# A change to a kernel

A Trainium2 kernel in raw Bass. Each change is traced through the code before it is run; then its result is given, and at the end why.

## The inputs

The reference program's inputs, by name, type and shape:

~~~text
L0_attn_x: float32 [2, 1024, 512]
L0_attn_wq: float32 [512, 4096]
L0_attn_wk: float32 [512, 1024]
L0_attn_wv: float32 [512, 1024]
L0_attn_wo: float32 [4096, 512]
L0_ffn_w12: float32 [1024, 512]
L0_ffn_b12: float32 [1024]
L0_ffn_w3: float32 [512, 512]
L0_ffn_b3: float32 [512]
L0_c: float32 [2, 512]
L0_wmod: float32 [512, 3072]
~~~

## The kernel

This version passes the check below. Parts that the changes do not touch are left out, as marked.

~~~python
from contextlib import ExitStack
import concourse.bass as bass
from concourse import mybir
P = 128
F32 = mybir.dt.float32
F32R = mybir.dt.float32r
U8 = mybir.dt.uint8
ALU = mybir.AluOpType
ACT = mybir.ActivationFunctionType
AX = mybir.AxisListType
EPS = 1e-5
MIN_GATE = 0.25
LOWEST = -3.4028234663852886e38
class Frame:
# ... lines 15 to 19 left out
    def wait(self, sem, per, k):
        if self.regs is None:
            if per * self.s + k > 0:
                self.eng.wait_ge(sem, per * self.s + k)
# ... lines 24 to 28 left out
        self.eng.wait_ge(sem, reg)
# ... lines 30 to 35 left out
def adaln_block(nc, x, wq, wk, wv, wo, w12, b12, w3, b3, cond, wmod, cos, sin, x1_spill, out):
    B, SEQ, D = x.shape
    DH = cos.shape[0]
    NKV = wk.shape[1] // DH
    G = wq.shape[1] // DH // NKV
    M = w3.shape[0]
    KT = D // P
# ... lines 43 to 46 left out
    assert (B, NT, KT, G, DH, M, D) == (2, 8, 4, 4, 128, 512, 512)
    STEPS = B * NKV
    with ExitStack() as ctx:
        def sb(name, shape, dt):
            return ctx.enter_context(nc.sbuf_tensor(name, shape, dt))
        def sem(name):
            return ctx.enter_context(nc.semaphore(name))
        base = {}
        def sbr(name, shape, dt):
            base[name] = nc.sbuf_base
            return sb(name, shape, dt)
        def over(name, region, offset, shape, dt):
            return nc.alloc_sbuf_tensor_at(name, shape, dt, offset=base[region] + offset)
        hT = sb("hT", [P, 2, KT, SEQ], F32R)
        wp = sb("wp", [P, 2, 6, 512], F32R)
        wos = sb("wos", [P, 2, G, D], F32R)
        qT = [sbr(f"qT{i}", [P, 2, G, CT], F32R) for i in range(2)]
        kv = sb("kv", [P, 2, 2, SEQ], F32R)
        y = sbr("y", [P, NT, D], F32)
        tab = sbr("tab", [P, 2, SEQ], F32)
        bc = sb("bc", [P, 3, B, D], F32)
        st = sb("st", [P, 5, 512], F32)
# ... lines 69 to 79 stand in the diff
        modT = sb("modT", [P, 4, KT, B], F32)
        b12T = sb("b12T", [P, 8], F32)
        cT = sb("cT", [P, 2, B, KT], F32)
        csil = sb("csil", [P, KT, B], F32)
        half = sb("half", [P, 1], F32)
        stat = sb("stat", [P, 2, 6], F32)
        mv = sb("mv", [P, 2, 4], F32)
        mx = sb("mx", [P, 2, G], F32)
        nb = sb("nb", [P, 2, G], F32)
        sums = sb("sums", [P, 2, G], F32)
# ... lines 90 to 98 stand in the diff
        pS = ctx.enter_context(nc.psum_tensor("pS", [P, 1024], F32))
# ... lines 100 to 106 stand in the diff
        (u_scores, u_own, u_merge, u_max, u_nbias, u_exp, u_rsum, u_norm, u_trans, u_phi, u_plo, u_mask, u_av,
         u_ohi, u_olo, u_op, u_y) = (sem(n) for n in (
             "u_scores", "u_own", "u_merge", "u_max", "u_nbias", "u_exp", "u_rsum", "u_norm", "u_trans", "u_phi",
             "u_plo", "u_mask", "u_av", "u_ohi", "u_olo", "u_op", "u_y"))
        j_pe, j_act, j_done = sem("j_pe"), sem("j_act"), sem("j_done")
        v_turn, v_half = sem("v_turn"), sem("v_half")
        r_cos, r_sin, r_sum, r_hi = sem("r_cos"), sem("r_sin"), sem("r_sum"), sem("r_hi")
        w_in = [sem(f"w_in{i}") for i in range(5)]
        w_hi, w_lo = sem("w_hi"), sem("w_lo")
        x_in = [sem(f"x_in{i}") for i in range(2)]
        l_stat, l_var, l_rstd, l_norm, l_hi = (sem(n) for n in ("l_stat", "l_var", "l_rstd", "l_norm", "l_hi"))
        s_gated, s_fin, s_zero = sem("s_gated"), sem("s_fin"), sem("s_zero")
        s_spill = [sem(f"s_spill{i}") for i in range(NT)]
        x1_in = [sem(f"x1_in{i}") for i in range(2)]
        f_pe, f_silu, f_x4, f_hi, f_lo, f_out, f_gated, f_res, f_resb = (sem(n) for n in (
# ... lines 122 to 129 stand in the diff
        PER_J, PER_U, PER_W, PER_R, PER_V = 12, NT, 10, 10, 2
        def jbase(b):
            return 14 + 8 * b
        def batch_of(s0):
            return s0 // NKV
        LN0, LN_TILES = 14, 8
        FFN_JOB = jbase(1) + PER_J * STEPS - 6
        xseq = [("ln", t) for t in range(NT)]
        xseq += [("fin", 0), ("fin", 1), ("ln", 8), ("ln", 9), ("ln", 10), ("ln", 11), ("fin", 2), ("fin", 3),
# ... lines 139 to 144 left out
        def ln_job(L):
            if L < 4:
                return L
            if L < 8:
                return 6 + L
            t7 = jbase(0) + PER_J * 7 + 6
            if L < 12:
                return t7 + L - 8
            if L < 16:
                return t7 + 10 + L - 12
            if L < 20:
                return FFN_JOB + 12 + L - 16
            return FFN_JOB + 16 + L - 20
# ... lines 158 to 172 left out
        def weight_pieces(u):
            if u == 2:
                return [(6 + h, (wos[:, 0, h], wos[:, 1, h])) for h in range(G)]
            slots = {3: (0, 1, 2), 4: (3, 4), 5: (5,)}[u]
            return [(10 + i, (wp[:, 0, i, :], wp[:, 1, i, :])) for i in slots]
        @block.tensor
        def _(pe):
# ... lines 180 to 183 left out
            def trans(f, u):
# ... lines 185 to 187 left out
                for h in range(G):
                    last = nc.tensor.transpose(pTr[:, h * P:(h + 1) * P], pr[:, u % 2, h, :], ident[:])
                last.then_inc(u_trans, 1)
            def scores(f, u, b):
                t = u % NT
                f.wait(j_done, PER_J, jbase(b) - 1 + (6 if t >= CH else 0) + PER_J * (u // NT))
# ... lines 194 to 198 left out
                for h in range(G):
                    last = mm3(pS[:, h * 256 + lo:(h + 1) * 256], q[:, 0, h, qs], q[:, 1, h, qs],
                               kv[:, 0, 0, ks], kv[:, 1, 0, ks], True, True)
                last.then_inc(u_scores, 1)
            def p_times_v(f, u, b):
                t = u % NT
                f.wait(u_mask, PER_U, u + 1)
                f.wait(j_done, PER_J, jbase(b) + (6 if t >= CH else 0) + PER_J * (u // NT))
                for own in ((1, 0) if t else (0,)):
                    tt = t - own
                    v_hi, v_lo = (kv[:, i, 1, tt * P:(tt + 1) * P] for i in range(2))
                    last = mm3(pAv[:], v_hi, v_lo, pm[:, own, 0].rearrange("p h q -> p (h q)"),
                               pm[:, own, 1].rearrange("p h q -> p (h q)"), own == 1 or t == 0, own == 0)
                last.then_inc(u_av, 1)
            def out_proj(f, u):
# ... lines 214 to 216 left out
                for h in range(G):
                    last = mm3(pOp[:], oT[:, 0, h], oT[:, 1, h], wos[:, 0, h], wos[:, 1, h], h == 0, h == G - 1)
                last.then_inc(u_op, 1)
            def bank_free(f, per, j, r=None):
                f.wait(j_act, per, j - 1)
                if r is None:
                    f.wait(j_done, per, j - 1)
                else:
                    f.wait(r_cos, PER_R, r)
            def project(f, name, ch, j, w, r=None):
# ... lines 227 to 230 left out
                for k in range(KT):
                    last = mm3(o[:], wp[:, 0, i, k * P:(k + 1) * P], wp[:, 1, i, k * P:(k + 1) * P],
                               hT[:, 0, k, ch * CT:(ch + 1) * CT], hT[:, 1, k, ch * CT:(ch + 1) * CT],
                               k == 0, k == KT - 1)
                last.then_inc(j_pe, 1)
            def turn_v(f, j):
                f.wait(j_act, PER_J, j + 1)
                f.wait(j_done, PER_J, j - 5)
                for t in range(CH):
                    last = nc.tensor.transpose(pXx[:, t * P:(t + 1) * P], rB[:, j % 3, t * P:(t + 1) * P], ident[:])
                last.then_inc(v_turn, 1)
            def ln_transpose(L):
                j = ln_job(L)
                f0 = Frame(pe, 0)
                bank_free(f0, 0, j)
                pe.wait_ge(l_norm, L + 1)
                for k in range(KT):
                    last = nc.tensor.transpose(pP[j % 2][:, k * P:(k + 1) * P], xh[:, L % 2, k * P:(k + 1) * P],
                                               ident[:])
                last.then_inc(j_pe, 1)
            def weight_transpose(i):
                j = FFN_JOB + i
                W = 10 * STEPS + i
                bank_free(Frame(pe, 0), 0, j)
                pe.wait_ge(w_in[W % 5], 16 * (W // 5 + 1))
                for k in range(KT):
                    last = nc.tensor.transpose(pP[j % 2][:, k * P:(k + 1) * P], st[:, W % 5, k * P:(k + 1) * P],
                                               ident[:])
                last.then_inc(j_pe, 1)
            def slot_jobs(f, u, b):
                js, second = u // NT, u % NT >= CH
                for name in JOBS_OF_U[u % CH]:
                    project(f, name, 0 if second else 1,
                            jbase(b) + (6 if second else 0) + PER_J * js + SLOT[name],
                            10 * (js + second) + SLOT[name] + 1,
                            PER_R * js + (10 if second else 5) + SLOT[name] - 1 if SLOT[name] >= 2 else None)
# ... lines 267 to 270 left out
            def unit_step(f, u, b, jobs, late=lambda: None, prev=True, prev2=True):
                scores(f, u, b)
                if prev2:
                    p_times_v(f, u - 2, b if u >= 2 else b - 1)
                if prev:
                    trans(f, u - 1)
                jobs()
                if prev2:
                    out_proj(f, u - 2)
                late()
# ... lines 281 to 286 stand in the diff
                last.then_inc(s_row, 1)
            def mod_columns(kind, copied):
                for i in range(2):
# ... lines 290 to 296 stand in the diff
            nc.tensor.transpose(pXx[:, 0:B * KT], c8[:], ident[0:B * KT, 0:B * KT]).then_inc(s_cT, 1)
            ln_transpose(0)
            ln_transpose(1)
            pe.wait_ge(s_cdve, 3)
            mod_row(0)
            mod_row(1)
            mod_columns(0, 1)
            ln_transpose(2)
            ln_transpose(3)
            pe.wait_ge(j_done, 4)
            f0 = Frame(pe, 0)
            for name in SLOT:
                project(f0, name, 0, 4 + SLOT[name], SLOT[name] + 1, SLOT[name] - 1 if SLOT[name] >= 2 else None)
            mod_row(2)
            turn_v(f0, 9)
            ln_transpose(4)
            mod_row(3)
            ln_transpose(5)
            mod_row(4)
# ... lines 316 to 336 stand in the diff
                        unit_step(f, u, b, lambda: slot_jobs(f, u, b), lambda: slot_late(f, u, b))
                f = Frame(pe, s0 + NKV - 1)
                for u in range(2, CH):
                    unit_step(f, u, b, lambda: slot_jobs(f, u, b), lambda: slot_late(f, u, b))
                for u in range(CH, NT):
                    def jobs():
                        if b == 0:
                            t7 = jbase(0) + PER_J * 7 + 10
# ... lines 345 to 347 left out
                            if u == 5:
                                pe.wait_ge(j_done, ln_job(11) + 1)
# ... lines 350 to 362 left out
                    unit_step(f, u, b, jobs, late)
            def ff_up(c, mp):
                i = 4 * c + mp
                if mp == 0:
                    pe.wait_ge(j_done, ln_job(16 + 4 * c + 3) + 1)
# ... lines 368 to 370 left out
                banks = [pS[:, 0:512], pS[:, 512:1024]] if i % 2 == 0 else [pTr[:], pAv[:]]
                q = qT[c % 2]
                for part in range(2):
                    m = mp + 4 * part
                    for k in range(KT):
                        last = mm3(banks[part], hT[:, 0, k, m * P:(m + 1) * P], hT[:, 1, k, m * P:(m + 1) * P],
                                   q[:, 0, k, :], q[:, 1, k, :], k == 0, k == KT - 1)
                last.then_inc(f_pe, 1)
            def x4_of(c):
                return wos if c % 2 == 0 else kv[:].rearrange("p i a (m t) -> p i (a m) t", m=2)
            def ff_down(c, t):
# ... lines 382 to 385 left out
                o = [pOp, pXx][i % 2]
                x4 = x4_of(c)
                for m in range(4):
                    last = mm3(o[:], x4[:, 0, m, t * P:(t + 1) * P], x4[:, 1, m, t * P:(t + 1) * P],
                               wp[:, 0, m, :], wp[:, 1, m, :], m == 0, m == 3)
                last.then_inc(f_out, 1)
            fl = Frame(pe, STEPS)
            pe.wait_ge(j_done, FFN_JOB + 12)
# ... lines 394 to 413 left out
        def _(act):
            def split_weight(f, dst, W, slot):
                f.wait(w_in[slot], 32, 16 * (W // 5 + 1))
                nc.scalar.copy(dst, st[:, slot, :]).then_inc(w_hi, 1)
            def result_hi(f, u):
                f.wait(u_av, PER_U, u + 1)
                nc.scalar.copy(oT[:, 0].rearrange("p h q -> p (h q)"), pAv[:]).then_inc(u_ohi, 1)
            def p_hi(f, u):
                f.wait(u_trans, PER_U, u + 1)
                f.wait(u_mask, PER_U, u)
                nc.scalar.copy(pT[:, 0].rearrange("p h q -> p (h q)"), pTr[:]).then_inc(u_phi, 1)
# ... lines 425 to 429 left out
            def exps(f, u):
                f.wait(u_nbias, PER_U, u + 1)
                f.wait(u_norm, PER_U, u - 1)
                for h in range(G):
                    last = nc.scalar.activation(pr[:, u % 2, h, :], pr[:, u % 2, h, :], ACT.Exp,
                                                bias=nb[:, u % 2, h:h + 1], scale=SCALE,
                                                accum_out=sums[:, u % 2, h:h + 1])
                last.then_inc(u_exp, 1)
            def swap(f, j):
                f.wait(j_pe, PER_J, j + 1)
                f.wait(j_done, PER_J, j - 2)
                r = j % 3
                nc.scalar.copy(rB[0:64, r, :], pP[j % 2][64:128, :])
                nc.scalar.copy(rB[64:128, r, :], pP[j % 2][0:64, :]).then_inc(j_act, 1)
            def rope_hi(f, name, ch, j, r):
                f.wait(r_sum, PER_R, r)
                dst = kv[:, 0, 0, ch * CT:(ch + 1) * CT] if name == "K" else qT[ch][:, 0, SLOT[name] - 1, :]
                nc.scalar.copy(dst, rA[:, j % 3, :]).then_inc(r_hi, 1)
            def v_copy(f, j):
                f.wait(j_pe, PER_J, j + 1)
                f.wait(j_done, PER_J, j - 2)
                nc.scalar.copy(rB[:, j % 3, :], pP[j % 2][:]).then_inc(j_act, 1)
            def v_hi(f, ch, v):
                f.wait(v_turn, PER_V, v)
                nc.scalar.copy(kv[:, 0, 1, ch * CT:(ch + 1) * CT], pXx[:]).then_inc(v_half, 1)
            def jobs_act(f, u, b, js=0):
                t = u % NT
                a = t < CH
                ch = 1 if a else 0
                jb = jbase(b) + (0 if a else 6) + PER_J * js
                rb = (5 if a else 10) + PER_R * js
                def sw(n):
                    swap(f, jb + SLOT[n])
                def hi(n):
                    rope_hi(f, n, ch, jb + SLOT[n], rb + SLOT[n] + 1)
                if t % CH == 0:
                    sw("K"), sw("Q0")
                elif t % CH == 1:
                    hi("K"), hi("Q0"), sw("Q1")
                elif t % CH == 2:
                    hi("Q1"), sw("Q2"), sw("Q3")
                else:
                    hi("Q2"), hi("Q3"), v_copy(f, jb + 5), v_hi(f, ch, PER_V * js + (2 if a else 3))
            def ln_act(L):
                j = ln_job(L)
# ... lines 475 to 477 left out
                if j >= 3:
                    act.wait_ge(j_done, j - 2)
                for k in range(KT):
                    last = nc.scalar.activation(rA[:, j % 3, k * P:(k + 1) * P], pP[j % 2][:, k * P:(k + 1) * P],
                                                ACT.Identity, bias=modT[:, kind, k, b:b + 1],
                                                scale=modT[:, kind + 1, k, b:b + 1])
                last.then_inc(j_act, 1)
                act.wait_ge(j_act, j + 1)
                nc.scalar.copy(ln_dst(L, 0), rA[:, j % 3, :].rearrange("p (k t) -> p k t", k=KT)).then_inc(l_hi, 1)
            def weight_tr_act(i):
                j = FFN_JOB + i
                act.wait_ge(j_pe, j + 1)
                dst = hT[:, 0, :, i * P:(i + 1) * P] if i < 8 else wp[:, 0, 0:4, (i - 8) * P:(i - 7) * P]
                last = nc.scalar.copy(dst, pP[j % 2][:].rearrange("p (k t) -> p k t", k=KT))
                last.then_inc(j_act, 1)
            def splits(f, u, b):
                for k, dst in weight_pieces(u):
                    if k >= 10:
                        f.wait(j_pe, PER_J, jbase(b) + k - 10 + 1)
                    split_weight(f, dst[0], k, k % 5)
            def unit_step(f, u, b, jobs, prev=True, prev2=True, split=True):
                own_tile(f, u)
                if u == 2:
                    splits(f, u, b)
                if prev2:
                    result_hi(f, u - 2)
                if prev:
                    p_hi(f, u - 1)
                exps(f, u)
                jobs()
                if split and u in (3, 4, 5):
                    splits(f, u, b)
            act.dma_start(c8[:], cond.rearrange("b (k p) -> (b k) p", p=P)).then_inc(s_small, 16)
# ... lines 511 to 532 stand in the diff
            split_weight(f0, wp[:, 0, 0, :], 0, 0)
# ... lines 534 to 541 stand in the diff
                    swap(f0, j)
                if name not in ("K",):
                    prev_name = list(SLOT)[SLOT[name] - 1]
                    rope_hi(f0, prev_name, 0, j - 1, SLOT[prev_name] + 1)
                if name == "V":
                    v_copy(f0, j)
                    v_hi(f0, 0, 1)
            for L in range(4, 7):
                ln_act(L)
            act.wait_ge(s_mod, 1)
# ... lines 552 to 566 stand in the diff
                        unit_step(f, u, b, lambda: jobs_act(f, u, b, js=u // NT))
                f = Frame(act, s0 + NKV - 1)
                for u in range(2, NT):
                    def jobs():
                        if u < CH:
                            jobs_act(f, u, b)
                        elif b == 0:
                            t7 = jbase(0) + PER_J * 7 + 10
                            r7 = 10 * 7 + 10
# ... lines 576 to 594 left out
                        else:
                            act.wait_ge(s_modT, 2)
                            for L in range(16, 20):
                                ln_act(L)
                    unit_step(f, u, b, jobs, split=b == 0)
# ... lines 600 to 603 left out
            def ff_act(c, mp):
# ... lines 605 to 608 left out
                bank = pS[:, 0:512] if i % 2 == 0 else pTr[:]
                nc.scalar.activation(pr[:, i % 2].rearrange("p h q -> p (h q)"), bank, ACT.Silu,
                                     bias=b12T[:, mp:mp + 1]).then_inc(f_silu, 1)
# ... lines 612 to 617 left out
                nc.scalar.copy(x4[:, 0, mp, :], rB[:, i % 3, :]).then_inc(f_hi, 1)
# ... lines 619 to 624 left out
        def _(dve):
            def result_lo(f, u):
                f.wait(u_ohi, PER_U, u + 1)
                nc.vector.tensor_tensor(oT[:, 1].rearrange("p h q -> p (h q)"), pAv[:],
                                        oT[:, 0].rearrange("p h q -> p (h q)"), ALU.subtract).then_inc(u_olo, 1)
            def p_lo(f, u):
                f.wait(u_phi, PER_U, u + 1)
                nc.vector.tensor_tensor(pT[:, 1].rearrange("p h q -> p (h q)"), pTr[:],
                                        pT[:, 0].rearrange("p h q -> p (h q)"), ALU.subtract).then_inc(u_plo, 1)
# ... lines 634 to 650 left out
            def rope_cos(f, ch, j):
                f.wait(j_act, PER_J, j + 1)
                f.wait(j_done, PER_J, j - 2)
                nc.vector.tensor_tensor(rA[:, j % 3, :], pP[j % 2][:], tab[:, 0, ch * CT:(ch + 1) * CT],
                                        ALU.mult).then_inc(r_cos, 1)
# ... lines 656 to 660 left out
            def rope_lo(f, name, ch, j, r):
# ... lines 662 to 664 left out
                nc.vector.tensor_tensor(dst, rA[:, j % 3, :], hi, ALU.subtract).then_inc(j_done, 1)
            def v_lo(f, ch, v):
                f.wait(v_half, PER_V, v)
                nc.vector.tensor_tensor(kv[:, 1, 1, ch * CT:(ch + 1) * CT], pXx[:],
                                        kv[:, 0, 1, ch * CT:(ch + 1) * CT], ALU.subtract).then_inc(j_done, 1)
            def add_y(f, u, b):
# ... lines 671 to 673 left out
                nc.vector.tensor_tensor(y[:, t, :], y[:, t, :], pOp[:], ALU.add).then_inc(u_y, 1)
            def finish(f, u, b):
                t = u % NT
                f.wait(u_y, PER_U, u + 2)
                nc.vector.tensor_tensor(y[:, t, :], y[:, t, :], bc[:, 0, b, :], ALU.mult).then_inc(s_gated, 1)
# ... lines 679 to 682 left out
            def jobs_dve(f, u, b, mid, js=0):
                t = u % NT
                a = t < CH
                ch = 1 if a else 0
                jb = jbase(b) + (0 if a else 6) + PER_J * js
                rb = (5 if a else 10) + PER_R * js
                def cos_(n):
                    rope_cos(f, ch, jb + SLOT[n])
                def sum_(n):
                    rope_sum(f, jb + SLOT[n], rb + SLOT[n] + 1)
                def lo(n):
                    rope_lo(f, n, ch, jb + SLOT[n], rb + SLOT[n] + 1)
                if t % CH == 0:
                    mid(), cos_("K"), cos_("Q0")
                elif t % CH == 1:
                    sum_("K"), sum_("Q0"), mid(), lo("K"), lo("Q0"), cos_("Q1")
                elif t % CH == 2:
                    sum_("Q1"), mid(), lo("Q1"), cos_("Q2"), cos_("Q3")
                else:
                    sum_("Q2"), sum_("Q3"), mid(), lo("Q2"), lo("Q3")
# ... lines 703 to 706 left out
            def ln_norm(L):
# ... lines 708 to 717 left out
                if L >= 2:
                    dve.wait_ge(j_pe, ln_job(L - 2) + 1)
                last = nc.vector.tensor_scalar(xh[:, L % 2, :], src, mv[:, L % 2, 0:1], mv[:, L % 2, 3:4],
                                               ALU.subtract, ALU.mult)
                last.then_inc(l_norm, 1)
            def ln_lo(L):
                j = ln_job(L)
                dve.wait_ge(l_hi, L + 1)
                nc.vector.tensor_tensor(ln_dst(L, 1), rA[:, j % 3, :].rearrange("p (k t) -> p k t", k=KT),
                                        ln_dst(L, 0), ALU.subtract).then_inc(j_done, 1)
# ... lines 728 to 733 left out
            def weight_tr_lo(i):
                j = FFN_JOB + i
                dve.wait_ge(j_act, j + 1)
                dst, hi = ((hT[:, a, :, i * P:(i + 1) * P] if i < 8 else wp[:, a, 0:4, (i - 8) * P:(i - 7) * P])
                           for a in (1, 0))
                nc.vector.tensor_tensor(dst, pP[j % 2][:].rearrange("p (k t) -> p k t", k=KT), hi, ALU.subtract
                                        ).then_inc(j_done, 1)
            def split_weight(f, dst, W, slot):
                f.wait(w_hi, PER_W, W + 1)
                nc.vector.tensor_tensor(dst[1], st[:, slot, :], dst[0], ALU.subtract).then_inc(w_lo, 1)
            def splits(f, u):
                for k, dst in weight_pieces(u):
                    split_weight(f, dst, k, k % 5)
            def unit_step(f, u, b, jobs, late=lambda: None, prev=True, prev2=True, fin=False, split=True):
                merge(f, u)
                if u == 2:
                    splits(f, u)
                if prev2:
                    result_lo(f, u - 2)
                if prev:
                    p_lo(f, u - 1)
                jobs(lambda: recip(f, u))
                if split and u in (3, 4, 5):
                    splits(f, u)
                if prev2:
                    b2 = b if u >= 2 else b - 1
                    add_y(f, u - 2, b2)
                    if fin:
                        finish(f, u - 2, b2)
                late()
            dve.wait_ge(s_cact, 1)
            nc.vector.tensor_scalar(cT[:, 0], cT[:, 0], 1.0, None, ALU.add).then_inc(s_cdve, 1)
            dve.wait_ge(s_cdve, 1)
            nc.vector.reciprocal(cT[:, 1], cT[:, 0]).then_inc(s_cdve, 1)
            dve.wait_ge(s_cdve, 2)
            nc.vector.tensor_tensor(csil[:].rearrange("p k b -> p b k"),
# ... lines 770 to 776 stand in the diff
            def mod_out(kind):
                nc.vector.tensor_copy(modT[:, kind], pXx[:, 8 * kind:8 * kind + 8].rearrange(
                    "p (k b) -> p k b", k=KT))
                return nc.vector.tensor_scalar(modT[:, kind + 1], pXx[:, 8 * kind + 8:8 * kind + 16].rearrange(
# ... lines 781 to 792 stand in the diff
                if i:
                    rope_lo(f0, names[i - 1], 0, 3 + i, i)
                rope_sum(f0, 4 + i, i + 1)
                if i in (1, 2):
                    ln_norm(3 + i)
            rope_lo(f0, "Q3", 0, 8, 5)
            v_lo(f0, 0, 1)
            def gate_row(gate):
# ... lines 801 to 825 stand in the diff
                        unit_step(f, u, b, lambda mid: jobs_dve(f, u, b, mid, js=u // NT),
                                  lambda: late_dve(f, u, u // NT))
                f = Frame(dve, s0 + NKV - 1)
                for u in range(2, NT):
                    def jobs(mid):
                        if u < CH:
                            jobs_dve(f, u, b, mid)
                        elif b == 0:
                            t7 = jbase(0) + PER_J * 7 + 10
                            r7 = 10 * 7 + 10
                            fz = Frame(dve, 0)
                            if u == 4:
                                mid()
                                ln_group([8, 9, 10, 11])
                            if u == 5:
                                mid(), rope_cos(fz, 0, t7), rope_cos(fz, 0, t7 + 1)
                            if u == 6:
                                rope_sum(fz, t7, r7 + 1), rope_sum(fz, t7 + 1, r7 + 2), mid()
                                rope_lo(fz, "K", 0, t7, r7 + 1), rope_lo(fz, "Q0", 0, t7 + 1, r7 + 2)
                                rope_cos(fz, 0, t7 + 2), rope_cos(fz, 0, t7 + 3)
                            if u == 7:
                                rope_sum(fz, t7 + 2, r7 + 3), rope_sum(fz, t7 + 3, r7 + 4), mid()
# ... lines 848 to 850 left out
                        elif u < 7:
                            mid()
                            for i in range(4 * (u - 4), 4 * (u - 3)):
                                weight_tr_lo(i)
                        else:
                            mid()
# ... lines 857 to 864 left out
                    unit_step(f, u, b, jobs, late, fin=True, split=b == 0)
# ... lines 866 to 873 left out
            def ff_x4(c, mp):
# ... lines 875 to 879 left out
                bank = pS[:, 512:1024] if i % 2 == 0 else pAv[:]
                nc.vector.scalar_tensor_tensor(out=rB[:, i % 3, :], in0=bank, scalar=b12T[:, 4 + mp:5 + mp],
                                               in1=pr[:, i % 2].rearrange("p h q -> p (h q)"), op0=ALU.add,
                                               op1=ALU.mult).then_inc(f_x4, 1)
# ... lines 884 to 912 left out
        def _(pool):
            def mask(f, u):
# ... lines 915 to 917 left out
                for own in ((0, 1) if u % NT else (0,)):
                    for part in range(2):
                        sign, op = (1, ALU.is_ge) if own == 0 else (-1, ALU.is_gt)
                        last = nc.gpsimd.affine_select(out=pm[:, own, part], in_=pT[:, part], compare_op=op,
                                                       fill=0.0, base=0, pattern=[[0, G], [sign, P]],
                                                       channel_multiplier=-sign)
                last.then_inc(u_mask, 1)
            def normalise(f, u):
                f.wait(u_rsum, PER_U, u + 1)
                nc.gpsimd.tensor_tensor(pr[:, u % 2], pr[:, u % 2],
                                        rs[:, u % 2, :].unsqueeze(2).to_broadcast([P, G, P]), ALU.mult
                                        ).then_inc(u_norm, 1)
            def rope_sin(f, ch, j):
                f.wait(j_act, PER_J, j + 1)
                nc.gpsimd.tensor_tensor(rB[:, j % 3, :], rB[:, j % 3, :], tab[:, 1, ch * CT:(ch + 1) * CT],
                                        ALU.mult).then_inc(r_sin, 1)
# ... lines 934 to 942 left out
            def unit_step(f, u, b, jobs, prev=True):
                if prev:
                    mask(f, u - 1)
                normalise(f, u)
                jobs()
# ... lines 948 to 953 left out
            def residual_bias(i):
                pool.wait_ge(l_norm, 16 + i + 1)
                pool.wait_ge(s_bc, 6)
                nc.gpsimd.tensor_tensor(x1_tile(i), x1_tile(i), bc[:, 2, i // NT, :], ALU.add).then_inc(f_resb, 1)
            pool.memset(ident[:], 0.0).then_inc(s_const, 1)
            pool.memset(rA[:, 2, 0:P], 1.0).then_inc(s_const, 1)
            pool.memset(lowest[:], LOWEST)
            pool.memset(half[:], -0.5)
            pool.wait_ge(s_const, 2)
            nc.gpsimd.affine_select(out=ident[:], in_=ident[:], compare_op=ALU.not_equal, fill=1.0, base=0,
                                    pattern=[[-1, P]], channel_multiplier=1).then_inc(s_const, 1)
            nc.gpsimd.affine_select(out=rA[:, 2, 0:P], in_=rA[:, 2, 0:P], compare_op=ALU.is_gt, fill=0.0, base=0,
                                    pattern=[[1, P]], channel_multiplier=-1).then_inc(s_const, 1)
            pool.wait_ge(s_const, 4)
# ... lines 968 to 974 stand in the diff
                    ln_rstd(j - 1)
            ln_rstd(6)
            ln_rstd(7)
            pool.wait_ge(s_row, 4)
            pool.memset(y[:, 0:NT // 2], 0.0).then_inc(u_y, 1)
            pool.memset(y[:, NT // 2:NT], 0.0).then_inc(s_zero, 1)
            regs = loop_registers(pool, "pool", (PER_J, PER_U))
            for b in range(B):
                s0 = b * NKV
                f = Frame(pool, s0)
                for u in range(2):
                    unit_step(f, u, b, lambda: jobs_pool(f, u, b), prev=s0 > 0 or u > 0)
# ... lines 987 to 993 left out
                with nc.gpsimd.Fori(s0, s0 + NKV - 1) as s:
                    f = Frame(pool, s, regs, s0)
                    for u in range(2, NT + 2):
                        unit_step(f, u, b, lambda: jobs_pool(f, u, b, js=u // NT))
                f = Frame(pool, s0 + NKV - 1)
                for u in range(2, NT):
# ... lines 1000 to 1017 left out
                    unit_step(f, u, b, jobs)
# ... lines 1019 to 1039 left out
        def _(sp):
            def load_piece(f, W, src):
                slot = W % 5
                f.wait(w_lo, PER_W, W - 4)
                f.stand()
                sp.dma_start(st[:, slot, :] if src.shape[-1] == 512 and len(src.shape) == 2 else
                             st[:, slot, :].rearrange("p (k n) -> p k n", k=KT), src).then_inc(w_in[slot], 16)
            def column_piece(w, col):
                return w.rearrange("(k p) n -> p k n", p=P)[:, :, bass.ds(col, DH)]
            def load_wo(f, g):
                for h in range(G):
                    load_piece(f, 6 + h, wo[bass.ds(g * (G * DH) + h * DH, DH), :])
            def load_proj(f, g, W):
                load_piece(f, W, column_piece(wk, g * DH))
                for h in range(G):
                    load_piece(f, W + 1 + h, column_piece(wq, g * (G * DH) + h * DH))
                load_piece(f, W + 5, column_piece(wv, g * DH))
            def load_x(i):
                kind, t = xseq[i]
                if i >= 2:
                    before, tb = xseq[i - 2]
                    sp.wait_ge(l_norm if before == "ln" else s_fin, tb + 1)
                sp.dma_start(xin[:, i % 2, :], x[t // NT, (t % NT) * P:(t % NT + 1) * P, :]
                             ).then_inc(x_in[i % 2], 16)
            for i in range(4):
                load_x(i)
            f0 = Frame(sp, 0)
# ... lines 1067 to 1074 stand in the diff
                s0 = b * NKV
                with nc.sync.Fori(s0, s0 + NKV - 1) as s:
                    f = Frame(sp, s, regs, s0)
                    load_wo(f, s - s0)
                    load_proj(f, s - s0 + 1, 10)
                f = Frame(sp, s0 + NKV - 1)
                load_wo(f, NKV - 1)
                if b == 0:
                    load_proj(f, 0, 10)
                    for i in range(10, xpos[("fin", 9)] + 1):
                        load_x(i)
            for i in range(12):
                W = 10 * STEPS + i
                if W - 5 >= 10 * STEPS:
                    sp.wait_ge(j_pe, FFN_JOB + i - 5 + 1)
                else:
                    sp.wait_ge(w_lo, W - 4)
                sp.dma_start(st[:, W % 5, :], w12[i * P:(i + 1) * P, :] if i < 8 else
                             w3[(i - 8) * P:(i - 7) * P, :]).then_inc(w_in[W % 5], 16)
                for tile in {3: (10, 11), 7: (12,), 11: (13,)}.get(i, ()):
                    load_x(xpos[("fin", tile)])
            sp.wait_ge(j_done, jbase(1) + PER_J * (STEPS - 1) + 5)
            for t in range(4):
                sp.wait_ge(s_spill[t], 16)
            sp.dma_start(x1a[:], x1_spill[0:CT, :].rearrange("(t p) d -> p t d", p=P)
                         ).then_inc(x1_in[0], 16)
            for tile in (14, 15):
                load_x(xpos[("fin", tile)])
            for t in range(4, 8):
                sp.wait_ge(s_spill[t], 16)
            sp.wait_ge(u_av, PER_U * STEPS)
            sp.dma_start(x1b[:], x1_spill[CT:2 * CT, :].rearrange("(t p) d -> p t d", p=P)).then_inc(x1_in[1], 16)
            for i in range(2 * NT):
                sp.wait_ge(f_res, i + 1)
                sp.dma_start(out[i // NT, (i % NT) * P:(i % NT + 1) * P, :], st[:, i % 5, :]
                             ).then_inc(s_store[i % 5], 16)
            for i in range(5):
                sp.wait_ge(s_store[i], 16 * ((2 * NT - i + 4) // 5))
_INS = ["L0_attn_x", "L0_attn_wq", "L0_attn_wk", "L0_attn_wv", "L0_attn_wo", "L0_ffn_w12", "L0_ffn_b12", "L0_ffn_w3",
        "L0_ffn_b3", "L0_c", "L0_wmod"]
def kernel(**inputs):
# ... lines 1116 to 1130 left out
    take("rope_cos", _np.concatenate([_np.cos(angle), _np.cos(angle)]).astype(_np.float32))
    take("rope_sin", _np.concatenate([-_np.sin(angle), _np.sin(angle)]).astype(_np.float32))
# ... lines 1133 to 1137 left out
~~~

## The check

Each version is built for the chip and then run in the instruction-level simulator with its race detector on. The run must end, and the outputs must be finite and agree with the reference within bounds. A version can fail by a data race, a semaphore race, a deadlock, NaN or inf, wrong values, a read of memory that it has not written, or a refusal by the build. The simulator fills memory that was never written with NaN and refuses most reads of bytes that still belong to an earlier tile.

## Change 1, to the kernel above

~~~diff
--- before.py
+++ after.py
@@ -69,11 +69,11 @@
         rA = sb("rA", [P, 3, 512], F32)
         rB = sb("rB", [P, 3, 512], F32)
         pr = sb("pr", [P, 2, G, P], F32)
-        pT = sb("pT", [P, 2, G, P], F32R)
+        pT = sbr("pT", [P, 2, G, P], F32R)
         pm = sbr("pm", [P, 2, 2, G, P], F32R)
-        oT = sb("oT", [P, 2, G, P], F32R)
+        oT = sbr("oT", [P, 2, G, P], F32R)
         xin = sb("xin", [P, 2, D], F32)
-        xh = sb("xh", [P, 2, D], F32)
+        xh = sbr("xh", [P, 2, D], F32)
         ident = sb("ident", [P, P], F32)
         lowest = sb("lowest", [P, P], F32)
         older = sb("older", [P, P], U8)
@@ -90,9 +90,10 @@
         rs = sb("rs", [P, 2, G], F32)
         wm = [over(f"wm{i}", r, o, [P, KT, 512], F32) for i, (r, o) in enumerate(
             [("qT0", 0), ("qT0", 8192), ("y", 0), ("qT1", 0), ("qT1", 8192), ("y", 8192)])]
-        grow = over("grow", "pm", 0, [B, 2, D], F32)
-        gmag = over("gmag", "pm", 4096, [B, D], F32)
-        sel = over("sel", "pm", 6144, [B, B, P], F32)
+        grow = over("grow", "oT", 0, [B, 2, D], F32)
+        crow = over("crow", "pT", 0, [B, 2, D], F32)
+        gmag = over("gmag", "pm", 0, [B, D], F32)
+        sel = over("sel", "xh", 0, [B, B, P], F32)
         c8 = over("c8", "pm", 7168, [B * KT, P], F32)
         x1a = over("x1a", "tab", 0, [P, CH, D], F32)
         x1b = over("x1b", "pm", 0, [P, CH, D], F32)
@@ -100,7 +101,7 @@
         pTr, pAv, pOp, pXx, pP0, pP1 = (ctx.enter_context(nc.psum_tensor(n, [P, 512], F32))
                                         for n in ("pTr", "pAv", "pOp", "pXx", "pP0", "pP1"))
         pP = [pP0, pP1]
-        s_const, s_tab, s_small = sem("s_const"), sem("s_tab"), sem("s_small")
+        s_const, s_tab, s_b3, s_small = sem("s_const"), sem("s_tab"), sem("s_b3"), sem("s_small")
         s_wm = [sem(f"s_wm{i}") for i in range(6)]
         s_cT, s_cact, s_cdve, s_row, s_rowc, s_mod, s_modT, s_gdve, s_gate, s_bc = (sem(n) for n in (
             "s_cT", "s_cact", "s_cdve", "s_row", "s_rowc", "s_mod", "s_modT", "s_gdve", "s_gate", "s_bc"))
@@ -122,8 +123,8 @@
             "f_pe", "f_silu", "f_x4", "f_hi", "f_lo", "f_out", "f_gated", "f_res", "f_resb"))
         s_store = [sem(f"s_store{i}") for i in range(5)]
         ROW_BLOCK = [0, 1, 2, 5, 3, 4]
-        row_banks = [pTr[0:B, :], pAv[0:B, :], pOp[0:B, :], pS[0:B, 0:512], pS[0:B, 512:1024], pTr[0:B, :]]
-        gate_banks = [pAv[:], pOp[:], pS[:, 0:512], pS[:, 512:1024]]
+        row_banks = [bank[0:B, :] for bank in (pTr, pAv, pOp, pAv, pTr, pOp)]
+        gate_banks = [pAv[:], pOp[:], pXx[:], pAv[:]]
         block = ctx.enter_context(nc.Block())
         SLOT = {"K": 0, "Q0": 1, "Q1": 2, "Q2": 3, "Q3": 4, "V": 5}
         JOBS_OF_U = [("K", "Q0"), ("Q1",), ("Q2", "Q3"), ("V",)]
@@ -281,6 +282,8 @@
             def mod_row(r):
                 w = ROW_BLOCK[r]
                 pe.wait_ge(s_wm[w], 16)
+                if r == 5:
+                    pe.wait_ge(s_gdve, 3)
                 for k in range(KT):
                     last = nc.tensor.matmul(row_banks[r], csil[:, k, :], wm[w][:, k, :],
                                             start=(k == 0), stop=(k == KT - 1))
@@ -290,7 +293,7 @@
                     pe.wait_ge(s_rowc, copied + i)
                     for k in range(KT):
                         at = 8 * (kind + i) + 2 * k
-                        last = nc.tensor.transpose(pXx[:, at:at + B], pr[0:B, i, k, :], ident[0:B, 0:B])
+                        last = nc.tensor.transpose(pXx[:, at:at + B], crow[:, i, k * P:(k + 1) * P], ident[0:B, 0:B])
                 last.then_inc(s_mod, 1)
             pe.wait_ge(s_const, 4)
             pe.wait_ge(s_small, 16)
@@ -316,21 +319,33 @@
             ln_transpose(6)
             mod_row(5)
             ln_transpose(7)
-            pe.wait_ge(j_done, 10)
-            mod_columns(2, 3)
-            pe.wait_ge(s_gdve, 7)
-            for i in range(4):
-                nc.tensor.matmul(gate_banks[i], sel[:, i % 2, :], grow[:, i // 2, :], start=True, stop=True
-                                 ).then_inc(s_gate, 1)
-            pe.wait_ge(s_modT, 2)
-            pe.wait_ge(s_bc, 4)
+            def gates(pair):
+                for i in (2 * pair, 2 * pair + 1):
+                    if i == 0:
+                        pe.wait_ge(s_gdve, 7)
+                    if i == 2:
+                        pe.wait_ge(s_modT, 2)
+                    if i == 3:
+                        pe.wait_ge(s_bc, 1)
+                    nc.tensor.matmul(gate_banks[i], sel[:, i % 2, :], grow[:, i // 2, :], start=True, stop=True
+                                     ).then_inc(s_gate, 1)
             regs = loop_registers(pe, "pe", (PER_J, PER_U, PER_W))
             for b in range(B):
                 s0 = b * NKV
                 f = Frame(pe, s0)
-                pe.wait_ge(j_done, ln_job(8 * b + 7) + 1)
-                unit_step(f, 0, b, lambda: slot_jobs(f, 0, b), prev=b > 0, prev2=b > 0)
-                unit_step(f, 1, b, lambda: slot_jobs(f, 1, b), prev2=b > 0)
+                def first_jobs(u):
+                    if b == 0:
+                        if u == 0:
+                            pe.wait_ge(j_done, 10)
+                            mod_columns(2, 3)
+                        gates(u)
+                    if u == 0:
+                        pe.wait_ge(j_done, ln_job(8 * b + 7) + 1)
+                    slot_jobs(f, u, b)
+                for u in range(2):
+                    unit_step(f, u, b, lambda: first_jobs(u), prev=b > 0 or u > 0, prev2=b > 0)
+                if b == 0:
+                    pe.wait_ge(s_bc, 4)
                 with nc.tensor.Fori(s0, s0 + NKV - 1) as s:
                     f = Frame(pe, s, regs, s0)
                     for u in range(2, NT + 2):
@@ -511,22 +526,16 @@
             for i in (0, 1):
                 act.dma_start(wm[i][:], wmod[:, i * D:(i + 1) * D].rearrange("(k p) n -> p k n", p=P)
                               ).then_inc(s_wm[i], 16)
-            act.dma_start(tab[:, 0, :], cos).then_inc(s_tab, 16)
-            act.dma_start(tab[:, 1, :], sin).then_inc(s_tab, 16)
-            for b in range(B):
-                act.dma_start(bc[:, 2, b, :], b3.rearrange("(a n) -> a n", a=1).broadcast_to([P, D])
-                              ).then_inc(s_tab, 16)
-            act.dma_start(b12T[:], b12.rearrange("(m p) -> p m", p=P),
-                          allow_slow_non_contiguous=True).then_inc(s_tab, 16)
-            for i in (2, 5, 3, 4):
-                act.dma_start(wm[i][:], wmod[:, i * D:(i + 1) * D].rearrange("(k p) n -> p k n", p=P)
-                              ).then_inc(s_wm[i], 16)
             act.wait_ge(s_cT, 1)
             nc.scalar.activation(cT[:, 0].rearrange("p b k -> p (b k)"), pXx[:, 0:B * KT], ACT.Exp, scale=-1.0
                                  ).then_inc(s_cact, 1)
             def row_copy(r, slot):
                 act.wait_ge(s_row, r + 1)
-                nc.scalar.copy(pr[0:B, slot].rearrange("p h q -> p (h q)"), row_banks[r]).then_inc(s_rowc, 1)
+                nc.scalar.copy(crow[:, slot, :], row_banks[r]).then_inc(s_rowc, 1)
+            def gate_copies(pair):
+                for i in (2 * pair, 2 * pair + 1):
+                    act.wait_ge(s_gate, i + 1)
+                    nc.scalar.copy(bc[:, i // 2, i % 2, :], gate_banks[i]).then_inc(s_bc, 1)
             f0 = Frame(act, 0)
             row_copy(0, 0)
             row_copy(1, 1)
@@ -534,8 +543,8 @@
             act.wait_ge(s_modT, 1)
             for L in range(4):
                 ln_act(L)
-                split_weight(f0, wp[:, 0, L + 1, :], L + 1, L + 1)
-            split_weight(f0, wp[:, 0, 5, :], 5, 0)
+            for k in range(1, 6):
+                split_weight(f0, wp[:, 0, k, :], k, k % 5)
             for name in SLOT:
                 j = 4 + SLOT[name]
                 if name != "V":
@@ -552,15 +561,16 @@
             row_copy(4, 0)
             ln_act(7)
             row_copy(5, 1)
-            for i in range(4):
-                act.wait_ge(s_gate, i + 1)
-                nc.scalar.copy(bc[:, i // 2, i % 2, :], gate_banks[i]).then_inc(s_bc, 1)
             regs = loop_registers(act, "act", (PER_J, PER_U, PER_W, PER_V, 32))
             for b in range(B):
                 s0 = b * NKV
                 f = Frame(act, s0)
-                unit_step(f, 0, b, lambda: jobs_act(f, 0, b), prev=s0 > 0, prev2=s0 > 0)
-                unit_step(f, 1, b, lambda: jobs_act(f, 1, b), prev2=s0 > 0)
+                def first_jobs(u):
+                    if b == 0:
+                        gate_copies(u)
+                    jobs_act(f, u, b)
+                for u in range(2):
+                    unit_step(f, u, b, lambda: first_jobs(u), prev=s0 > 0 or u > 0, prev2=s0 > 0)
                 with nc.scalar.Fori(s0, s0 + NKV - 1) as s:
                     f = Frame(act, s, regs, s0)
                     for u in range(2, NT + 2):
@@ -770,7 +780,6 @@
                                     pXx[:, 0:B * KT].rearrange("p (b k) -> p b k", b=B), cT[:, 1], ALU.mult
                                     ).then_inc(s_cdve, 1)
             nc.vector.tensor_copy(older[:], rA[:, 2, 0:P]).then_inc(s_cdve, 1)
-            nc.vector.tensor_copy(sel[:], ident[0:B, 0:B].unsqueeze(2).to_broadcast([B, B, P])).then_inc(s_gdve, 1)
             f0 = Frame(dve, 0)
             for L in range(4):
                 ln_norm(L)
@@ -781,12 +790,12 @@
                     "p (k b) -> p k b", k=KT), 1.0, None, ALU.add)
             dve.wait_ge(s_mod, 1)
             mod_out(0).then_inc(s_modT, 1)
+            split_weight(f0, (wp[:, 0, 0, :], wp[:, 1, 0, :]), 0, 0)
             for L in range(4):
-                split_weight(f0, (wp[:, 0, L, :], wp[:, 1, L, :]), L, L)
                 ln_lo(L)
-            split_weight(f0, (wp[:, 0, 4, :], wp[:, 1, 4, :]), 4, 4)
-            split_weight(f0, (wp[:, 0, 5, :], wp[:, 1, 5, :]), 5, 0)
-            dve.wait_ge(s_tab, 80)
+            for k in range(1, 6):
+                split_weight(f0, (wp[:, 0, k, :], wp[:, 1, k, :]), k, k % 5)
+            dve.wait_ge(s_tab, 32)
             names = list(SLOT)
             for i in range(5):
                 rope_cos(f0, 0, 4 + i)
@@ -801,25 +810,32 @@
                 bank, g = row_banks[2 + gate], grow[:, gate, :]
                 dve.wait_ge(s_row, gate + 3)
                 nc.vector.tensor_scalar(g, bank, 0.0, 0.5, ALU.is_ge, ALU.subtract).then_inc(s_gdve, 1)
-                dve.wait_ge(s_gdve, 3 * gate + 2)
+                dve.wait_ge(s_gdve, 3 * gate + 1)
                 nc.vector.scalar_tensor_tensor(out=gmag[:], in0=g, scalar=4.0, in1=bank, op0=ALU.mult,
                                                op1=ALU.mult).then_inc(s_gdve, 1)
-                dve.wait_ge(s_gdve, 3 * gate + 3)
+                dve.wait_ge(s_gdve, 3 * gate + 2)
                 nc.vector.scalar_tensor_tensor(out=g, in0=gmag[:], scalar=2 * MIN_GATE, in1=g, op0=ALU.max,
                                                op1=ALU.mult).then_inc(s_gdve, 1)
             gate_row(0), ln_lo(4), ln_norm(6), gate_row(1), ln_lo(5), ln_norm(7), ln_lo(6), ln_lo(7)
-            dve.wait_ge(s_mod, 2)
-            mod_out(2).then_inc(s_modT, 1)
-            dve.wait_ge(s_bc, 4)
-            for b in range(B):
-                nc.vector.tensor_tensor(bc[:, 2, b, :], bc[:, 2, b, :], bc[:, 1, b, :], ALU.mult).then_inc(s_bc, 1)
+            nc.vector.tensor_copy(sel[:], ident[0:B, 0:B].unsqueeze(2).to_broadcast([B, B, P])).then_inc(s_gdve, 1)
             regs = loop_registers(dve, "dve", (PER_J, PER_U, PER_W, PER_V))
             for b in range(B):
                 s0 = b * NKV
                 f = Frame(dve, s0)
+                def first_jobs(u, mid):
+                    if (b, u) == (0, 0):
+                        dve.wait_ge(s_mod, 2)
+                        mod_out(2).then_inc(s_modT, 1)
+                    jobs_dve(f, u, b, mid)
                 for u in range(2):
-                    unit_step(f, u, b, lambda mid: jobs_dve(f, u, b, mid), prev=s0 > 0 or u > 0, prev2=s0 > 0,
+                    unit_step(f, u, b, lambda mid: first_jobs(u, mid), prev=s0 > 0 or u > 0, prev2=s0 > 0,
                               fin=b > 0)
+                if b == 0:
+                    dve.wait_ge(s_bc, 4)
+                    dve.wait_ge(s_b3, 48)
+                    for i in range(B):
+                        nc.vector.tensor_tensor(bc[:, 2, i, :], bc[:, 2, i, :], bc[:, 1, i, :], ALU.mult
+                                                ).then_inc(s_bc, 1)
                 with nc.vector.Fori(s0, s0 + NKV - 1) as s:
                     f = Frame(dve, s, regs, s0)
                     for u in range(2, NT + 2):
@@ -968,7 +984,7 @@
             for L in range(4):
                 ln_rstd(L)
             f0 = Frame(pool, 0)
-            pool.wait_ge(s_tab, 80)
+            pool.wait_ge(s_tab, 32)
             for j in range(4, 9):
                 rope_sin(f0, 0, j)
                 if j in (5, 6):
@@ -1067,8 +1083,19 @@
             load_piece(f0, 0, column_piece(wk, 0))
             for h in range(G):
                 load_piece(f0, 1 + h, column_piece(wq, h * DH))
+            sp.dma_start(tab[:, 0, :], cos).then_inc(s_tab, 16)
+            sp.dma_start(tab[:, 1, :], sin).then_inc(s_tab, 16)
+            load_x(4), load_x(5)
             load_piece(f0, 5, column_piece(wv, 0))
-            for i in range(4, 10):
+            for i in ROW_BLOCK[2:]:
+                sp.dma_start(wm[i][:], wmod[:, i * D:(i + 1) * D].rearrange("(k p) n -> p k n", p=P)
+                             ).then_inc(s_wm[i], 16)
+            for b in range(B):
+                sp.dma_start(bc[:, 2, b, :], b3.rearrange("(a n) -> a n", a=1).broadcast_to([P, D])
+                             ).then_inc(s_b3, 16)
+            sp.dma_start(b12T[:], b12.rearrange("(m p) -> p m", p=P),
+                         allow_slow_non_contiguous=True).then_inc(s_b3, 16)
+            for i in range(6, 10):
                 load_x(i)
             regs = loop_registers(sp, "sp", (PER_W,))
             for b in range(B):
~~~

### Trace

1. Hunks in order.
 - `pT`, `oT`, `xh` become `sbr`, which only records their bases.
 - `grow` moves to `oT`+0, new `crow` goes on `pT`+0, `gmag` on `pm`+0, `sel` on `xh`+0. `c8` stays at `pm`+7168.
 - New semaphore `s_b3`. `row_banks` is pTr, pAv, pOp, pAv, pTr, pOp; `gate_banks` is pAv, pOp, pXx, pAv.
 - PE: `mod_row(5)` waits `s_gdve` 3; `mod_columns` reads `crow`; `mod_columns(2, 3)` and the gate matmuls move into units 0 and 1 of batch 0; the `ln_job(8b+7)+1` wait moves behind `scores`.
 - ACT: table, bias and four `wm` loads leave its queue; row copies go to `crow`; weight splits are regrouped; gate copies move into units 0 and 1.
 - DVE: `sel` copy comes after `ln_lo(7)`, splits are regrouped, `s_gdve` values shift by one, `mod_out(2)` and the `bc` products move.
 - Pool: `s_tab` 32. SP: takes the removed loads, and `load_x(4)`, `load_x(5)` come before weight piece 5.

2. Overlays. `grow` [2, 2, 512] F32 is 4096 bytes per partition; `oT` is 2·4·128·4 = 4096. `crow` and `pT` have the same two sizes. `gmag` is 2048 bytes at `pm` 0, below `c8` at 7168. `sel` is 2·128·4 = 1024 bytes, inside `xh` slot 0 (2048). All fit, and no space is added.

3. Does `sel` overwrite `xh` slot 0 while PE still transposes L=6? The copy follows `ln_lo(6)`, whose `dve.wait_ge(l_hi, L + 1)` needs 7. That comes from ACT, which computes from the bank that PE filled for job 12. The transpose has therefore finished. The next writer is `ln_norm(8)`, in the last step of batch 0, long after DVE's `dve.wait_ge(s_bc, 4)`; count 4 follows the fourth gate matmul, the last read of `sel`. Safe at both ends.

4. `crow` writers and readers. `row_copy(0, 0)` and `row_copy(1, 1)` raise `s_rowc` to 1 and 2; `mod_columns(0, 1)` waits 1 and 2. `row_copy(4, 0)` overwrites slot 0 after ACT's `act.wait_ge(s_mod, 1)`, so PE's first reads are complete. Rows 4 and 5 make 3 and 4, the values `mod_columns(2, 3)` waits for. Does `p_hi(0)` write `pT` too soon? It waits `u_trans` 1, raised by `trans(f, 0)` in PE's unit 1, behind the columns of unit 0. Matmuls complete in program order, as the Trainium skill page "TensorE: Matmul & The Clock Gate" states, so `crow` has been consumed.

5. `grow` lies under `oT`. The first `oT` write is `result_hi(f, 0)` in ACT's unit 2, after `u_av` 1, raised by PE behind both gate pairs. `gmag` lies under `pm`: `mask(f, 0)` runs in Pool's unit 1 after `p_lo` of unit 0 on DVE, which follows `gate_row(1)`; the mask's own wait is left out, but it reads the `pT` halves that `p_lo` writes. Closed on DVE's order.

6. `s_gdve` by hand. `gate_row(0)` makes 1, 2, 3 with internal waits 1 and 2. `gate_row(1)` makes 4, 5, 6 with waits 4 and 5, so the second `gmag` write follows count 3, the first gate's last read. `sel` makes 7. PE waits 3 and 7. Only DVE increments, so each value has one meaning.

7. Row banks reused. Row 3 into pAv: row 1 was copied at `s_rowc` 2, which PE waited for in `mod_columns(0, 1)`. Row 4 into pTr: row 0 is covered likewise. Row 5 into pOp: row 2 is read by DVE in the first two instructions of `gate_row(0)`, and `pe.wait_ge(s_gdve, 3)` covers both. Could that wait hang? PE has already passed `ln_transpose(6)`, whose `l_norm` 7 comes from `ln_norm(6)`, issued behind `gate_row(0)`. It cannot.

8. Gate banks. Gate 0 writes pAv, last read by `gate_row(1)`; count 7 closes it. Gate 1 writes pOp; row 5 was copied at `s_rowc` 4, waited for in `mod_columns`. Gate 2 writes pXx, read by `mod_out(2)`; `s_modT` 2 closes it. Gate 3 writes pAv again; `s_bc` 1 says gate 0 is copied. `mod_columns(2, 3)` itself writes pXx after `j_done` 10, that is after `v_lo` of job 9. The next users, `p_times_v(0)`, `out_proj(0)` and `turn_v`, come behind `pe.wait_ge(s_bc, 4)`. `trans(0)` into pTr comes after row 4's copy. The PSUM page of the Trainium skill makes two engines in one bank and quadrant an error; no unordered pair appears here.

9. Moved wait. `scores(f, 0, 0)` waits `j_done` 13, so jobs 0 to 12 are done, which contains K and Q (4 to 8). It writes pS, no longer a row or gate bank. For batch 1 the frame gives 12·8 + 21 = 117, and the batch's K, Q and V jobs end at 113. Only `slot_jobs` reads `hT` of L7 or L15, and the wait for 14 or 118 stands before it.

10. Deadlock in units 0 and 1. PE: scores, columns, gates 0 and 1, wait 14, projections. DVE: merge, `s_mod` 2, `mod_out`, recip, cosines. ACT: own tile, exps, gate copies 0 and 1, swaps. `s_mod` 2 needs only row copies already issued ahead of the unit. In unit 1 PE needs `u_norm` 1 for `trans(0)`, then `s_modT` 2 and `s_bc` 1, all from unit 0. `s_bc` 4 needs ACT's copies, standing before its unit 1 jobs. DVE adds its two `s_bc` counts only after waiting for 4, so waits for 1 and 4 cannot be met by them. No cycle.

11. Regrouped splits. ACT: piece 0, L0 to L3, pieces 1 to 5. DVE uses the same order. `ln_act(3)` needs `j_done` 1, from `ln_lo(0)`, which needs only `l_hi` 1 behind DVE's piece 0. Piece 5 needs slot 0 freed by `w_lo` 1, at DVE's piece 0. Fine.

12. SP order. `load_x(4)` and `load_x(5)` wait `l_norm` 3 and 4; `ln_norm(2)` and `ln_norm(3)` need only `j_pe` 1 and 2, from `ln_transpose(0)` and `(1)`, ahead of any wait on a later SP load. Piece 5 follows, then `wm` 2, 5, 3, 4 for rows 2 to 5. PE's projections need piece 5, which precedes them. No loop.

13. Loads by semaphore. `tab` is two loads, 32, awaited in full by DVE and Pool. `s_b3` gets three, 48, awaited before the `bc` products; `b12T` is used only in the later feed-forward phase, after work chained from DVE. `wm` 2 and 5 lie in `y`, which Pool clears after `s_row` 4; `wm` 3 and 4 lie in `qT1`, first written from unit 1's jobs, behind rows 4 and 5.

14. Every new overlay and bank reuse has an ordering wait. The riskiest access is gate 2 into pXx over the columns `mod_out(2)` reads, closed by `pe.wait_ge(s_modT, 2)`; next is row 5 into pOp, closed by `pe.wait_ge(s_gdve, 3)`. The left-out bodies of `merge`, `own_tile` and `mask` are the remaining doubt. The forecast is a pass.

Verdict before the run: it passes the check (chance of passing: 88 in 100).

### Result

The version passed the check.

## Why change 1 passed

A near version failed with a data race:

~~~text
PsumBankConflict: PSUM bank conflict (core 0): PE WRITE(pS) and the earlier Activation READ(pS) both use PSUM bank 1, partitions 0-31, and nothing orders them: the earlier instruction is Activation instruction #65 and engine PE is only synchronized with Activation instructions through #64.
Prior Instruction I-3613 : ACT TensorCopy wait:S[s_row]>=5 out=[dt.float32@crow_56_set:[[1024, 2], [1, 512]]] in=[dt.float32@pS_set+512:[[1024, 2], [1, 512]]]  update:S[s_rowc]++1
[cut]
~~~

From that version to this one:

~~~diff
--- before.py
+++ after.py
@@ -124,5 +124,5 @@
         s_store = [sem(f"s_store{i}") for i in range(5)]
         ROW_BLOCK = [0, 1, 2, 5, 3, 4]
-        row_banks = [pTr[0:B, :], pAv[0:B, :], pOp[0:B, :], pS[0:B, 0:512], pS[0:B, 512:1024], pTr[0:B, :]]
+        row_banks = [bank[0:B, :] for bank in (pTr, pAv, pOp, pAv, pTr, pOp)]
         gate_banks = [pAv[:], pOp[:], pXx[:], pAv[:]]
         block = ctx.enter_context(nc.Block())
@@ -283,4 +283,6 @@
                 w = ROW_BLOCK[r]
                 pe.wait_ge(s_wm[w], 16)
+                if r == 5:
+                    pe.wait_ge(s_gdve, 3)
                 for k in range(KT):
                     last = nc.tensor.matmul(row_banks[r], csil[:, k, :], wm[w][:, k, :],
~~~

The easiest place to break is the first unit of batch 0. `scores(f, 0, 0)` now writes `pS` before `mod_columns(2, 3)`, whose `pe.wait_ge(s_rowc, copied + i)` makes PE wait for the copies of rows 4 and 5. The one printed wait of `scores` is for `j_done` 13, reached by `ln_lo(6)`; lines 194 to 198 are left out. ACT issues `row_copy(4, 0)` after `ln_act(6)`, so that count does not cover the copy.

The near version kept row 4 in `pS[0:B, 512:1024]`. Its message names that copy: I-3613, waiting `s_row` 5 and reading `pS_set+512` into `crow`, is Activation #65, and PE is synchronized only through #64. The PE write is cut from the message; in the printed code the first PE write to `pS` after row 4 is `scores`. In the kernel before the change the same row bank was safe because `mod_columns(2, 3)` came before the first `scores`.

The new `row_banks` removes the pair. Row 4 goes to `pTr`, whose next writer is `trans(f, 0)` in unit 1, behind `s_rowc` 4. Row 5 then takes `pOp`, which held row 2; `pe.wait_ge(s_gdve, 3)` follows both DVE reads in `gate_row(0)`. Row 3 goes to `pAv`, free since `s_rowc` 2, and gate 0 waits for `s_gdve` 7.

The bank rule comes from the message and from the Trainium skill's PSUM page. Neither version was run on a chip.

The trace in hindsight. Step 9 decided it with "It writes pS, no longer a row or gate bank", and steps 7 and 8 closed the banks that replaced it. Step 9 did not name the copy of row 4 that `j_done` 13 leaves open.

Step 10 is false in "`s_mod` 2 needs only row copies": PE must also pass `scores`, with its `j_done` 13, and `pe.wait_ge(j_done, 10)`. Both counts come from work issued earlier, so no cycle follows.

Step 12 is false in "need only `j_pe` 1 and 2": `ln_norm` also reads its source tile and `mv`, and the lines before that wait are left out.

Step 5 is false in "the `pT` halves that `p_lo` writes": `p_lo` writes only `pT[:, 1]`, and `p_hi` writes `pT[:, 0]` before it, so the order is the same.

Step 5's mask wait, step 10's `u_norm` wait and the `merge` and `own_tile` bodies rested on left-out lines. The pass settles these doubts for the simulator.

To carry over. When a startup stage that waits for copies out of PSUM is moved behind the first main-loop write, check each bank still being copied against that write, and check that the counts the write waits for include the copy itself.
